# The output accumulators are opened inside the tail schedule, the tail is reordered, and the count of finished down products is re-based

A Trainium2 kernel in raw Bass, reviewed for correctness before it was run.

## The reference

~~~python
import numpy as np
import jax
import jax.numpy as jnp
def _softmax(x, axis=-1):
    return jax.nn.softmax(x, axis=axis)
def _gelu(x):
    return jax.nn.gelu(x, approximate=True)
def _silu(x):
    return jax.nn.silu(x)
def _sigmoid(x):
    return jax.nn.sigmoid(x)
def _layernorm(x, axis=-1, eps=1e-05):
    m = jnp.mean(x, axis=axis, keepdims=True)
    v = jnp.var(x, axis=axis, keepdims=True)
    return (x - m) / jnp.sqrt(v + eps)
def _scatter_add(tgt, idx, src, axis=0):
    return tgt.at[idx].add(src)
def _segment_sum(src, seg, n):
    return jax.ops.segment_sum(src, seg, n)
kernel_name = 'mk_vit_tower_d1_tok_img512_r4_31053d'
def setup_inputs(seed: int=0):
    np.random.seed(seed)
    _w = jnp.asarray
    def _rec_inputs():
        import jax
        import jax.numpy as jnp
        _rk = jax.random.key(seed)
        x = -0.000356955 + 1 * jax.random.normal(jax.random.fold_in(_rk, 1), (32, 3, 112, 112), jnp.float32)
        return x
    x = _rec_inputs()
    def _L0_tok_setup():
        import jax, jax.numpy as jnp
        import numpy as np
        IMG = 112
        P = 16
        C = 3
        D = 128
        DC = 8
        DS = 4
        NH = IMG // P
        NPATCH = NH * NH
        PDIM = C * P * P
        BATCH = 32
        EPS = 1e-05
        key = jax.random.key(seed)
        ks = jax.random.split(key, 10)
        def lin(k, fan_in, shape):
            bound = 1.0 / np.sqrt(fan_in)
            return jax.random.uniform(k, shape, jnp.float32, -bound, bound)
        return {'images': jax.random.normal(ks[0], (BATCH, C, IMG, IMG), jnp.float32), 'W_patch': lin(ks[1], PDIM, (PDIM, D)), 'b_patch': jnp.zeros((D,), jnp.float32), 'pos_embed': jax.random.normal(ks[2], (1, NPATCH, D), jnp.float32) * 0.02, 'W_coord': lin(ks[3], D, (D, DC)), 'b_coord': jnp.zeros((DC,), jnp.float32), 'W_spinor': lin(ks[4], D, (D, DS)), 'b_spinor': jnp.zeros((DS,), jnp.float32), 'W_embed': lin(ks[5], DC, (DC, D)), 'b_embed': jnp.zeros((D,), jnp.float32), 'ln_gamma': jnp.ones((D,), jnp.float32), 'ln_beta': jnp.zeros((D,), jnp.float32), 'W_out': lin(ks[6], D, (D, D)), 'b_out': jnp.zeros((D,), jnp.float32)}
    _L0_tok_all = _L0_tok_setup()
    _L0_tok_in = {k: v for k, v in _L0_tok_all.items() if k in ('W_patch', 'b_patch', 'pos_embed', 'W_coord', 'b_coord', 'W_spinor', 'b_spinor', 'W_embed', 'b_embed', 'ln_gamma', 'ln_beta', 'W_out', 'b_out')}
    del _L0_tok_all
    def _L0_attn_setup():
        import jax, jax.numpy as jnp
        import numpy as np
        D_MODEL = 128
        N_HEADS = 8
        HEAD_DIM = D_MODEL // N_HEADS
        WINDOW = 5
        def _ocr_pattern_mask(S, dtype):
            idx = jnp.arange(S)
            band = jnp.abs(idx[:, None] - idx[None, :]) <= WINDOW
            return jnp.where(band, jnp.asarray(0.1, dtype), jnp.asarray(0.0, dtype))
        key = jax.random.key(seed)
        ks = jax.random.split(key, 12)
        B, S = (4, 512)
        x = jax.random.normal(ks[0], (B, S, D_MODEL), dtype=jnp.float32)
        ocr_context = jax.random.randint(ks[1], (B, S), 0, 100, dtype=jnp.int64)
        scale = 0.02
        Wq = jax.random.normal(ks[2], (D_MODEL, D_MODEL), dtype=jnp.float32) * scale
        bq = jax.random.normal(ks[3], (D_MODEL,), dtype=jnp.float32) * scale
        Wk = jax.random.normal(ks[4], (D_MODEL, D_MODEL), dtype=jnp.float32) * scale
        bk = jax.random.normal(ks[5], (D_MODEL,), dtype=jnp.float32) * scale
        Wv = jax.random.normal(ks[6], (D_MODEL, D_MODEL), dtype=jnp.float32) * scale
        bv = jax.random.normal(ks[7], (D_MODEL,), dtype=jnp.float32) * scale
        Wo = jax.random.normal(ks[8], (D_MODEL, D_MODEL), dtype=jnp.float32) * scale
        bo = jax.random.normal(ks[9], (D_MODEL,), dtype=jnp.float32) * scale
        ocr_bias = jax.random.normal(ks[10], (D_MODEL,), dtype=jnp.float32)
        return {'x': x, 'ocr_context': ocr_context, 'Wq': Wq, 'bq': bq, 'Wk': Wk, 'bk': bk, 'Wv': Wv, 'bv': bv, 'Wo': Wo, 'bo': bo, 'ocr_bias': ocr_bias}
    _L0_attn_all = _L0_attn_setup()
    _L0_attn_in = {k: v for k, v in _L0_attn_all.items() if k in ('ocr_context', 'Wq', 'bq', 'Wk', 'bk', 'Wv', 'bv', 'Wo', 'bo', 'ocr_bias')}
    del _L0_attn_all
    def _L0_ffn_setup():
        import jax, jax.numpy as jnp
        import numpy as np
        TOP_K = 6
        CAP_FACTOR = 2.0
        key = jax.random.key(seed)
        ks = jax.random.split(key, 9)
        B, S, D, F, E, SH = (4, 512, 128, 64, 64, 2)
        return {'x': jax.random.normal(ks[0], (B, S, D), jnp.float32), 'router_w': jax.random.normal(ks[1], (E, D), jnp.float32) * 0.02, 'bias': jnp.zeros((E,), jnp.float32), 'shared_w_gate': jax.random.normal(ks[2], (SH, F, D), jnp.float32) * 0.02, 'shared_w_up': jax.random.normal(ks[3], (SH, F, D), jnp.float32) * 0.02, 'shared_w_down': jax.random.normal(ks[4], (SH, D, F), jnp.float32) * 0.02, 'w_gate': jax.random.normal(ks[5], (E, F, D), jnp.float32) * 0.02, 'w_up': jax.random.normal(ks[6], (E, F, D), jnp.float32) * 0.02, 'w_down': jax.random.normal(ks[7], (E, D, F), jnp.float32) * 0.02}
    _L0_ffn_all = _L0_ffn_setup()
    _L0_ffn_in = {k: v for k, v in _L0_ffn_all.items() if k in ('router_w', 'bias', 'shared_w_gate', 'shared_w_up', 'shared_w_down', 'w_gate', 'w_up', 'w_down')}
    del _L0_ffn_all
    return {'x': x, 'L0_tok_W_patch': _L0_tok_in['W_patch'], 'L0_tok_b_patch': _L0_tok_in['b_patch'], 'L0_tok_pos_embed': _L0_tok_in['pos_embed'], 'L0_tok_W_coord': _L0_tok_in['W_coord'], 'L0_tok_b_coord': _L0_tok_in['b_coord'], 'L0_tok_W_spinor': _L0_tok_in['W_spinor'], 'L0_tok_b_spinor': _L0_tok_in['b_spinor'], 'L0_tok_W_embed': _L0_tok_in['W_embed'], 'L0_tok_b_embed': _L0_tok_in['b_embed'], 'L0_tok_ln_gamma': _L0_tok_in['ln_gamma'], 'L0_tok_ln_beta': _L0_tok_in['ln_beta'], 'L0_tok_W_out': _L0_tok_in['W_out'], 'L0_tok_b_out': _L0_tok_in['b_out'], 'L0_attn_ocr_context': _L0_attn_in['ocr_context'], 'L0_attn_Wq': _L0_attn_in['Wq'], 'L0_attn_bq': _L0_attn_in['bq'], 'L0_attn_Wk': _L0_attn_in['Wk'], 'L0_attn_bk': _L0_attn_in['bk'], 'L0_attn_Wv': _L0_attn_in['Wv'], 'L0_attn_bv': _L0_attn_in['bv'], 'L0_attn_Wo': _L0_attn_in['Wo'], 'L0_attn_bo': _L0_attn_in['bo'], 'L0_attn_ocr_bias': _L0_attn_in['ocr_bias'], 'L0_ffn_router_w': _L0_ffn_in['router_w'], 'L0_ffn_bias': _L0_ffn_in['bias'], 'L0_ffn_shared_w_gate': _L0_ffn_in['shared_w_gate'], 'L0_ffn_shared_w_up': _L0_ffn_in['shared_w_up'], 'L0_ffn_shared_w_down': _L0_ffn_in['shared_w_down'], 'L0_ffn_w_gate': _L0_ffn_in['w_gate'], 'L0_ffn_w_up': _L0_ffn_in['w_up'], 'L0_ffn_w_down': _L0_ffn_in['w_down']}
def reference(x, L0_tok_W_patch, L0_tok_b_patch, L0_tok_pos_embed, L0_tok_W_coord, L0_tok_b_coord, L0_tok_W_spinor, L0_tok_b_spinor, L0_tok_W_embed, L0_tok_b_embed, L0_tok_ln_gamma, L0_tok_ln_beta, L0_tok_W_out, L0_tok_b_out, L0_attn_ocr_context, L0_attn_Wq, L0_attn_bq, L0_attn_Wk, L0_attn_bk, L0_attn_Wv, L0_attn_bv, L0_attn_Wo, L0_attn_bo, L0_attn_ocr_bias, L0_ffn_router_w, L0_ffn_bias, L0_ffn_shared_w_gate, L0_ffn_shared_w_up, L0_ffn_shared_w_down, L0_ffn_w_gate, L0_ffn_w_up, L0_ffn_w_down):
    import jax
    import jax.numpy as jnp
    def _L0_tok_ref(images, W_patch, b_patch, pos_embed, W_coord, b_coord, W_spinor, b_spinor, W_embed, b_embed, ln_gamma, ln_beta, W_out, b_out):
        import jax, jax.numpy as jnp
        import numpy as np
        IMG = 112
        P = 16
        C = 3
        D = 128
        DC = 8
        DS = 4
        NH = IMG // P
        NPATCH = NH * NH
        PDIM = C * P * P
        BATCH = 32
        EPS = 1e-05
        B = images.shape[0]
        patches = images.reshape(B, C, NH, P, NH, P)
        patches = patches.transpose(0, 2, 4, 1, 3, 5).reshape(B, NPATCH, PDIM)
        x = patches @ W_patch + b_patch + pos_embed
        coords = x @ W_coord + b_coord
        spinor = x @ W_spinor + b_spinor
        K0 = jnp.sum(spinor * spinor, axis=-1)
        x_manifold = coords @ W_embed + b_embed
        x_enh = x_manifold * K0[..., None] + x
        mu = jnp.mean(x_enh, axis=-1, keepdims=True)
        var = jnp.mean(jnp.square(x_enh - mu), axis=-1, keepdims=True)
        x_norm = (x_enh - mu) * jax.lax.rsqrt(var + EPS) * ln_gamma + ln_beta
        return x_norm @ W_out + b_out
    def _L0_attn_ref(x, ocr_context, Wq, bq, Wk, bk, Wv, bv, Wo, bo, ocr_bias):
        import jax, jax.numpy as jnp
        import numpy as np
        D_MODEL = 128
        N_HEADS = 8
        HEAD_DIM = D_MODEL // N_HEADS
        WINDOW = 5
        def _ocr_pattern_mask(S, dtype):
            idx = jnp.arange(S)
            band = jnp.abs(idx[:, None] - idx[None, :]) <= WINDOW
            return jnp.where(band, jnp.asarray(0.1, dtype), jnp.asarray(0.0, dtype))
        B, S, D = x.shape
        H, hd = (N_HEADS, HEAD_DIM)
        q = (x @ Wq.T + bq).reshape(B, S, H, hd)
        k = (x @ Wk.T + bk).reshape(B, S, H, hd)
        v = (x @ Wv.T + bv).reshape(B, S, H, hd)
        q = q + ocr_bias.reshape(H, hd)
        scores = jnp.einsum('bqhd,bkhd->bhqk', q, k) / np.sqrt(hd).astype(x.dtype)
        scores = scores + _ocr_pattern_mask(S, scores.dtype)
        attn = jax.nn.softmax(scores, axis=-1)
        out = jnp.einsum('bhqk,bkhd->bqhd', attn, v).reshape(B, S, D)
        return out @ Wo.T + bo
    def _L0_ffn_ref(x, router_w, bias, shared_w_gate, shared_w_up, shared_w_down, w_gate, w_up, w_down):
        import jax, jax.numpy as jnp
        import numpy as np
        TOP_K = 6
        CAP_FACTOR = 2.0
        B, S, D = x.shape
        E = router_w.shape[0]
        K = TOP_K
        N = B * S
        C = max(1, int(N * K * CAP_FACTOR / E))
        router_logits = jnp.einsum('bsd,ed->bse', x, router_w) + bias
        hg = jnp.einsum('bsd,efd->bsef', x, shared_w_gate)
        hu = jnp.einsum('bsd,efd->bsef', x, shared_w_up)
        shared_out = jnp.einsum('bsef,edf->bsd', jax.nn.silu(hg) * hu, shared_w_down)
        shared_out = shared_out / shared_w_gate.shape[0]
        router_probs = jax.nn.softmax(router_logits, axis=-1)
        topk_p, topk_i = jax.lax.top_k(router_probs, K)
        topk_p = topk_p / (jnp.sum(topk_p, axis=-1, keepdims=True) + 1e-09)
        x_flat = x.reshape(N, D)
        flat_e = topk_i.reshape(-1)
        flat_g = topk_p.reshape(-1)
        token_ids = jnp.repeat(jnp.arange(N), K)
        order = jnp.argsort(flat_e)
        se = flat_e[order]
        st = token_ids[order]
        sg = flat_g[order]
        M = se.shape[0]
        pos = jnp.arange(M)
        is_first = jnp.concatenate([jnp.ones((1,), bool), se[1:] != se[:-1]])
        group_starts = jax.lax.cummax(pos * is_first.astype(pos.dtype))
        slot = pos - group_starts
        valid = slot < C
        safe_slot = jnp.where(valid, slot, C)
        expert_in = jnp.zeros((E, C + 1, D), x.dtype).at[se, safe_slot].set(x_flat[st])
        expert_gate = jnp.zeros((E, C + 1), x.dtype).at[se, safe_slot].set(sg)
        expert_tok = jnp.full((E, C + 1), N, jnp.int32).at[se, safe_slot].set(st.astype(jnp.int32))
        expert_mask = jnp.zeros((E, C + 1), bool).at[se, safe_slot].set(valid)
        expert_in = expert_in[:, :C]
        expert_gate = expert_gate[:, :C]
        expert_tok = expert_tok[:, :C]
        expert_mask = expert_mask[:, :C]
        hg = jnp.einsum('ecd,efd->ecf', expert_in, w_gate)
        hu = jnp.einsum('ecd,efd->ecf', expert_in, w_up)
        expert_out = jnp.einsum('ecf,edf->ecd', jax.nn.silu(hg) * hu, w_down)
        fm = expert_mask.reshape(-1)
        dst = jnp.where(fm, expert_tok.reshape(-1), N)
        fg = jnp.where(fm, expert_gate.reshape(-1), jnp.zeros((), x.dtype))
        sparse = jax.ops.segment_sum(fg[:, None] * expert_out.reshape(-1, D), dst, num_segments=N + 1)[:N]
        return shared_out + sparse.reshape(B, S, D)
    h = _L0_tok_ref(x, L0_tok_W_patch, L0_tok_b_patch, L0_tok_pos_embed, L0_tok_W_coord, L0_tok_b_coord, L0_tok_W_spinor, L0_tok_b_spinor, L0_tok_W_embed, L0_tok_b_embed, L0_tok_ln_gamma, L0_tok_ln_beta, L0_tok_W_out, L0_tok_b_out)
    h = h + _L0_attn_ref(_layernorm(h, axis=-1), L0_attn_ocr_context, L0_attn_Wq, L0_attn_bq, L0_attn_Wk, L0_attn_bk, L0_attn_Wv, L0_attn_bv, L0_attn_Wo, L0_attn_bo, L0_attn_ocr_bias)
    h = h + _L0_ffn_ref(_layernorm(h, axis=-1), L0_ffn_router_w, L0_ffn_bias, L0_ffn_shared_w_gate, L0_ffn_shared_w_up, L0_ffn_shared_w_down, L0_ffn_w_gate, L0_ffn_w_up, L0_ffn_w_down)
    return h
_drawn_inputs = setup_inputs
def setup_inputs(seed=0):
    import zlib
    import numpy as np
    out = dict(_drawn_inputs(seed))
    spreads = {'L0_tok_b_patch': (0.0, 0.1),
     'L0_tok_b_coord': (0.0, 0.1),
     'L0_tok_b_spinor': (0.0, 0.1),
     'L0_tok_b_embed': (0.0, 0.1),
     'L0_tok_ln_gamma': (1.0, 0.2),
     'L0_tok_ln_beta': (0.0, 0.1),
     'L0_tok_b_out': (0.0, 0.1),
     'L0_ffn_bias': (0.0, 0.8)}
    factors = {'L0_attn_Wq': 8.0,
     'L0_attn_bq': 8.0,
     'L0_attn_Wk': 8.0,
     'L0_attn_bk': 8.0,
     'L0_attn_bv': 7.944,
     'L0_attn_ocr_bias': 8.0,
     'L0_ffn_router_w': 8.0,
     'L0_ffn_shared_w_gate': 8.0,
     'L0_ffn_shared_w_up': 8.0,
     'L0_ffn_shared_w_down': 8.0,
     'L0_ffn_w_gate': 8.0,
     'L0_ffn_w_up': 8.0,
     'L0_ffn_w_down': 8.0}
    for name, (base, spread) in spreads.items():
        noise = np.random.default_rng([zlib.crc32(name.encode()), seed]).standard_normal(out[name].shape)
        drawn = base * np.exp(spread * noise) if base else spread * noise
        out[name] = jnp.asarray(drawn.astype(out[name].dtype))
    for name, factor in factors.items():
        out[name] = (out[name] * factor).astype(out[name].dtype)
    return out
~~~

## The kernel before

This version passed the check below.

Parts that the change does not touch are left out, as marked.

~~~python
from contextlib import ExitStack
import numpy as np
import concourse.bass as bass
from concourse import mybir
F32 = mybir.dt.float32
F32R = mybir.dt.float32r
ACT = mybir.ActivationFunctionType
ALU = mybir.AluOpType
AX_X = mybir.AxisListType.X
P = 128
IMAGES, CHANNELS, IMG, PATCH = 32, 3, 112, 16
GRID = IMG // PATCH
SEQ = GRID * GRID
N = IMAGES * SEQ
KT = CHANNELS * PATCH * PATCH // P
DC, DS = 8, 4
HEADS, HD = 8, 16
HP = HEADS // 2
WINDOW = 5
E, FF, TOPK, SHARED = 64, 64, 6, 2
CAPACITY = max(1, int(N * TOPK * 2.0 / E))
EPS = 1e-5
CH = 4
CI = IMAGES // CH
CW = CI * SEQ
PW = 2 * SEQ
PAIRS = IMAGES // 2
TILES = CW // PW
QW = 64
XP = E // 2
LAG = 3
SENTINEL = -3.0e38
W_SPINCO, W_OUT, W_Q, W_K, W_V, W_O, W_ROUTER, W_EMBED = 0, 40, 168, 296, 424, 552, 1064, 1128
V0 = W_EMBED + 128
CO_AT = 32
(V_PATCH, V_EMBED, V_GAMMA, V_BETA, V_OUT, V_BQ, V_BK, V_OCR, V_BO, V_COORD, V_SPIN,
 V_BV) = range(V0, V0 + 12)
W_POS = V0 + 13
W_RBIAS = W_POS + SEQ
WCOLS = W_RBIAS + E
C_IDENT, C_CENTER, C_MEAN, C_ONES, C_BANDQ = 0, 128, 256, 384, 512
C_BANDK, C_PARITY, C_IMAGE, C_EPS = 640, 640 + CW, 642 + CW, 644 + CW
C_HP = C_EPS + 1
CCOLS = C_HP + HP
def build(nc, patches, w_patch, weights, consts, experts, gate_scratch, out):
    ctx = ExitStack()
    with ctx:
        def sb(name, shape, dt=F32):
            return ctx.enter_context(nc.sbuf_tensor(name, shape, dt))
        def sem(name):
            return ctx.enter_context(nc.semaphore(name))
# ... lines 52 to 116 left out
        bank = [ctx.enter_context(nc.psum_tensor(f"bank{i}", [P, 512], F32)) for i in range(8)]
# ... lines 118 to 143 left out
        scores_mm, smax_ready, sshift_ready, probs_ready, ssum_ready, rsum_ready = (
            sem("scores_mm"), sem("smax_ready"), sem("sshift_ready"), sem("probs_ready"), sem("ssum_ready"), sem("rsum_ready"))
        pT_mm, probsT_ready, o_mm, onorm_ready, oT_mm, oT_ready, proj_mm, h2_ready = (
            sem("pT_mm"), sem("probsT_ready"), sem("o_mm"), sem("onorm_ready"), sem("oT_mm"), sem("oT_ready"), sem("proj_mm"), sem("h2_ready"))
        x2h_ready, x2l_ready = sem("x2h_ready"), sem("x2l_ready")
        logits_mm, logits_ready = sem("logits_mm"), sem("logits_ready")
        top8_ready, lshift_ready, top6_ready, marked_ready, chosen_ready, lexp_ready, lsel_ready, lsum_step = (
            sem("top8_ready"), sem("lshift_ready"), sem("top6_ready"), sem("marked_ready"), sem("chosen_ready"), sem("lexp_ready"),
            sem("lsel_ready"), sem("lsum_step"))
        gsel_ready, gT_mm, gT_ready, rank_ready, gateT_ready, gate_stored = (
            sem("gsel_ready"), sem("gT_mm"), sem("gT_ready"), sem("rank_ready"), sem("gateT_ready"), sem("gate_stored"))
        s_wraw = [sem(f"expert_in{s}") for s in range(2)]
        s_gfirst = [sem(f"first_gates_in{c}") for c in range(CH)]
        s_gbc = [sem(f"gates_in{s}") for s in range(2)]
        wgu_high, wgu_low, wd_high, wd_low = sem("wgu_high"), sem("wgu_low"), sem("wd_high"), sem("wd_low")
        hidh_ready, hidl_ready = sem("hidh_ready"), sem("hidl_ready")
        gu_mm, actg_ready, prod_ready, hid_ready, down_mm = sem("gu_mm"), sem("actg_ready"), sem("prod_ready"), sem("hid_ready"), sem("down_mm")
        result_ready, s_out = sem("result_ready"), sem("out_stored")
        def w(a, n, rows=P):
            return wts[0:rows, a:a + n]
        def c_(a, n, rows=P):
            return cst[0:rows, a:a + n]
        ident = c_(C_IDENT, P)
        x2flat, x2hflat, x2lflat = (a[:, :, :].rearrange("p a b -> p (a b)") for a in (x2, x2h, x2l))
        qflat, kflat = qT[:, :, :].rearrange("p a b -> p (a b)"), kT[:, :, :].rearrange("p a b -> p (a b)")
        chunk = [slice(c * CW, (c + 1) * CW) for c in range(CH)]
        def bcast(ap, axis, count):
            ap = ap.unsqueeze(axis)
            shape = list(ap.shape)
            shape[axis] = count
            return ap.to_broadcast(shape)
        def waves(stages):
            return [(n - c, c) for n in range(stages + CH - 1) for c in reversed(range(CH)) if 0 <= n - c < stages]
        TOK_STAGES = 11
        TAIL = (("attend", PAIRS), ("attend", PAIRS + 1), ("project", 3), ("logits", 1), ("centre", 3), ("variance", 3), ("choose", 0),
                ("logits", 2), ("gate_up", 0), ("choose", 1), ("norm", 3), ("logits", 3), ("choose", 2), ("scale", 0), ("gate_up", 1), ("gates", 0),
                ("choose", 3), ("scale", 1), ("hidden", 0), ("admit", 0), ("gates", 1), ("scale", 2), ("hidden", 1), ("scale", 3), ("gate_up", 2),
                ("gates", 2), ("admit", 1), ("hidden", 2), ("gates", 3), ("admit", 2), ("gate_up", 3), ("admit", 3), ("hidden", 3))
        def tail(stages):
            for name, c in TAIL:
                if name in stages:
                    stages[name](c)
        block = ctx.enter_context(nc.Block())
        @block.sync
        def _(sp):
            sp.dma_start(wpatch[:, :, :], w_patch).then_inc(s_wpatch, 16)
            sp.dma_start(pat[:, :, chunk[0]], patches[:, :, chunk[0]]).then_inc(s_pat[0], 16)
            sp.dma_start(wts[:, :], weights).then_inc(s_weights, 16)
            sp.dma_start(cst[:, :], consts).then_inc(s_consts, 16)
            for c in range(1, CH):
                sp.dma_start(pat[:, :, chunk[c]], patches[:, :, chunk[c]]).then_inc(s_pat[c], 16)
            for s in range(2):
                sp.dma_start(wraw[:, s, :], experts[s]).then_inc(s_wraw[s], 16)
            for c in range(CH):
                sp.wait_ge(gateT_ready, c + 1)
                sp.dma_start(gate_scratch[:, chunk[c]], gateT[:, c, :]).then_inc(gate_stored, 16)
                sp.wait_ge(gate_stored, 16 * (c + 1))
                for j in range(2):
                    sp.dma_start(gbc[:, j, chunk[c]], bcast(gate_scratch[2 * j:2 * j + 2, chunk[c]], 1, FF)).then_inc(s_gfirst[c], 16)
            def load_gates(j, s):
                sp.dma_start(gbc[:, s, :], bcast(gate_scratch[bass.ds(2 * j, 2), :], 1, FF)).then_inc(s_gbc[s], 16)
# ... lines 205 to 212 left out
            refill_weights(3, 1)
            with sp.Fori(0, (XP - 4) // 2) as r:
                q = 2 + 2 * r
                for v in range(2):
# ... lines 217 to 222 left out
            for c in range(CH):
                sp.wait_ge(result_ready, c + 1)
                sp.dma_start(out[:, chunk[c]], result[:, c, :]).then_inc(s_out, 16)
            sp.wait_ge(s_out, 16 * CH)
        @block.tensor
        def _(pe):
# ... lines 229 to 240 left out
            def spinors_coordinates(c):
# ... lines 242 to 246 left out
                pe.wait_ge(x0_ready, c + 1)
                pe.matmul(bB[c][0:CO_AT + DC, 0:CW], w(W_SPINCO, CO_AT + DC), x0[:, c, :], start=True, stop=True).then_inc(cs_mm, 1)
            def manifold(c):
                pe.wait_ge(spinco_ready, c + 1)
                pe.matmul(bA[c][:, 0:CW], w(W_EMBED, P, DC), coords[:, c, :], start=True, stop=True)
                pe.matmul(bB[c][:, 0:CW], c_(C_ONES, P, DS), spin2[:, c, :], start=True, stop=True).then_inc(man_mm, 1)
            def centre(n, c, src, ready):
                pe.wait_ge(ready, c + 1)
                pe.matmul(bA[c][:, 0:CW], c_(C_CENTER, P), src, start=True, stop=True).then_inc(cen_mm[n], 1)
            def variance(n, c):
                pe.wait_ge(sq_ready[n], c + 1)
                pe.matmul(bB[c][:, 0:CW], c_(C_MEAN, P), sq[:, c, :], start=True, stop=True).then_inc(var_mm[n], 1)
            def tokenizer_out(c):
                pe.wait_ge(norm_ready[0], c + 1)
                pe.matmul(bB[c][:, 0:CW], w(W_OUT, P), ynorm[:, c, :], start=True, stop=True).then_inc(h1_mm, 1)
            def queries_keys(c):
                pe.wait_ge(norm_ready[1], c + 1)
                pe.matmul(bA[c][:, 0:CW], w(W_Q, P), xn[:, chunk[c]], start=True, stop=True)
                pe.matmul(bB[c][:, 0:CW], w(W_K, P), xn[:, chunk[c]], start=True, stop=True).then_inc(qk_mm, 1)
            stages = (patch_product, spinors_coordinates, manifold, lambda c: centre(0, c, xenh[:, c, :], xenh_ready),
                      lambda c: variance(0, c), None, tokenizer_out, lambda c: centre(1, c, h1[:, chunk[c]], h1_ready),
# ... lines 268 to 271 left out
            def project_v(j, s, n):
                pe.wait_ge(xpair_ready, j + 1)
                if n >= 1:
                    pe.wait_ge(vdiag_ready, j)
                pe.matmul(b_v[0:PW, 0:P], xpair[:, s, :], w(W_V, P), start=True, stop=True).then_inc(v_mm, 1)
            def scores(j, s, n):
                pe.wait_ge(qdiag_ready, j + 1)
# ... lines 279 to 286 left out
            def transpose_probs(j, s, n):
                pe.wait_ge(probs_ready, j + 1)
                if n >= 1:
                    pe.wait_ge(probsT_ready, j)
                for hp in range(HP):
                    last = pe.transpose(b_pT[0:PW, hp * P:(hp + 1) * P], probs[:, s, hp, :, :].rearrange("p a b -> p (a b)"), ident)
                last.then_inc(pT_mm, 1)
            def weigh_values(j, s, n):
                pe.wait_ge(probsT_ready, j + 1)
                pe.wait_ge(vdiag_ready, j + 1)
                if n >= 1:
# ... lines 298 to 302 left out
            def transpose_out(j, s, n):
                pe.wait_ge(onorm_ready, j + 1)
                if n >= 1:
                    pe.wait_ge(oT_ready, j)
                pe.transpose(b_oT[:, 0:P], onorm[:, s, :], ident).then_inc(oT_mm, 1)
            def project_out(c):
                pe.wait_ge(oT_ready, TILES * (c + 1))
                for m in range(2):
# ... lines 311 to 313 left out
                last.then_inc(proj_mm, 1)
            def attend(j, n, between=None):
                if n < PAIRS:
                    scores(j, n % 2, n)
# ... lines 318 to 329 left out
            pe.wait_ge(band_ready, 2)
            def centre_out(c):
                pe.wait_ge(h2_ready, c + 1)
                pe.matmul(b_cen[:, 0:CW], c_(C_CENTER, P), h2[:, bass.ds(c * CW, CW)], start=True, stop=True).then_inc(cen_mm[2], 1)
            def variance_out(c):
                pe.wait_ge(sq_ready[2], c + 1)
                pe.matmul(b_var[:, 0:CW], c_(C_MEAN, P), sq[:, 0, :], start=True, stop=True).then_inc(var_mm[2], 1)
            for n in range(TILES):
                attend(n, n)
            with pe.Fori(0, CH - 1) as r:
                for u in range(TILES):
# ... lines 341 to 343 left out
                    if u == 2:
                        variance_out(r)
            def router_logits(c):
                pe.wait_ge(norm_ready[2], c + 1)
                if c == 0:
                    pe.wait_ge(vdiag_ready, PAIRS)
                else:
                    pe.wait_ge(logits_ready, c)
# ... lines 352 to 355 left out
                last.then_inc(logits_mm, 1)
            def gates_by_expert(c):
                pe.wait_ge(gsel_ready, c + 1)
                if c < 2:
                    pe.wait_ge(oT_ready, PAIRS)
                else:
                    pe.wait_ge(gT_ready, c - 1)
                    pe.wait_ge(rank_ready, c - 1)
                for t in range(TILES):
                    last = pe.transpose(b_gT[c % 2][:, t * PW:(t + 1) * PW], gsel[:, c, t, :], c_(C_IDENT, PW, PW))
                last.then_inc(gT_mm, 1)
            def gate_up(k, p, c, hs, first=False):
                g, u = b_gu[c % 2]
                if c == 0:
                    pe.wait_ge(wgu_low, p + 1)
                if not first:
                    pe.wait_ge(prod_ready, k - 1)
                for b, a in ((g, 0), (u, P)):
                    pe.matmul(b[:, 0:CW], wh[:, hs, a:a + P], x2h[:, c, :], start=True, stop=False)
                    pe.matmul(b[:, 0:CW], wh[:, hs, a:a + P], x2l[:, c, :], start=False, stop=False)
                    last = pe.matmul(b[:, 0:CW], wl[:, hs, a:a + P], x2h[:, c, :], start=False, stop=True)
                last.then_inc(gu_mm, 1)
            def down(k, p, c, hs):
                if c == 0:
                    pe.wait_ge(wd_low, p + 1)
                pe.wait_ge(hidl_ready, k + 1)
                a = 2 * P
                for x, y in ((wh, hidh), (wh, hidl), (wl, hidh)):
                    last = pe.matmul(b_sum[c][:, 0:CW], x[:, hs, a:a + P], y[:, c, :], start=False, stop=True, skip_group_check=True)
                last.then_inc(down_mm, 1)
            def shared_gate_up(c):
                if c == 1:
                    pe.wait_ge(logits_ready, CH)
                pe.wait_ge(x2l_ready, c + 1)
                gate_up(c, 0, c, 0, first=(c < 2))
            tail({"logits": router_logits, "attend": lambda n: attend(n, n, (lambda: router_logits(0)) if n == PAIRS else None), "project": project_out, "centre": centre_out,
                  "variance": variance_out, "gates": gates_by_expert,
                  "gate_up": shared_gate_up})
            pe.wait_ge(gT_ready, CH)
            pe.wait_ge(rank_ready, CH)
            for c in range(CH):
                pe.matmul(b_sum[c][:, 0:CW], ident, h2[:, chunk[c]], start=True, stop=True)
            for c in range(CH - LAG):
                down(c, 0, c, 0)
            with pe.Fori(0, XP // 2) as r:
                for v in range(2):
                    p = 2 * r + (v + 1)
                    for c in range(CH):
                        gate_up(CH * p + c, p, c, (v + 1) % 2)
                        back = c - LAG
                        if back < 0:
                            down(CH * p + back, p - 1, back + CH, v)
                        else:
                            down(CH * p + back, p, back, (v + 1) % 2)
            for c in range(CH - LAG, CH):
                down(CH * XP + c, XP, c, XP % 2)
        @block.scalar
        def _(act):
            act.preload_act_table_set("natural_log_exp_and_others")
            act.wait_ge(s_weights, 16)
            act.wait_ge(s_consts, 16)
            def take_spinco(c):
                act.wait_ge(cs_mm, c + 1)
# ... lines 419 to 426 left out
            def deviation(n, c):
                act.wait_ge(var_mm[n], c + 1)
                act.activation(logvar[:, c, :], bB[c][:, 0:CW], ACT.Ln, bias=c_(C_EPS, 1), scale=2.0).then_inc(logvar_ready[n], 1)
                act.wait_ge(logvar_ready[n], c + 1)
                act.activation(rstd[:, c, :], logvar[:, c, :], ACT.Exp, scale=-0.5).then_inc(rstd_ready[n], 1)
            def take_h1(c):
                if c == 0:
                    act.wait_ge(bias_ready, 2)
                act.wait_ge(h1_mm, c + 1)
                act.activation(h1[:, chunk[c]], bB[c][:, 0:CW], ACT.Identity, bias=btok[:, :]).then_inc(h1_ready, 1)
            def take_q(c):
                if c == 0:
                    act.wait_ge(qbias_ready, 1)
                act.wait_ge(qk_mm, c + 1)
                act.activation(qT[:, c, :], bA[c][:, 0:CW], ACT.Identity, bias=qbias[:, :], scale=1.0 / HD ** 0.5).then_inc(q_ready, 1)
            stages = (None, take_spinco, take_manifold, lambda c: squares(0, c), lambda c: deviation(0, c), None, take_h1,
                      lambda c: squares(1, c), lambda c: deviation(1, c), None, take_q)
            for k, c in waves(TOK_STAGES):
                if stages[k]:
                    stages[k](c)
            def split_gate_up(p, hs, first=False):
                act.wait_ge(s_wraw[hs], 8 * (p - hs) + 16)
                if not first:
                    act.wait_ge(gu_mm, CH * (p - 1))
                act.activation(wh[:, hs, 0:2 * P], wraw[:, hs, 0:2 * P], ACT.Copy).then_inc(wgu_high, 1)
            def split_down(p, hs, first=False):
                if not first:
                    act.wait_ge(down_mm, CH * (p - 1))
                act.activation(wh[:, hs, 2 * P:3 * P], wraw[:, hs, 2 * P:3 * P], ACT.Copy).then_inc(wd_high, 1)
            for p in range(2):
                split_gate_up(p, p, True)
                split_down(p, p, True)
            def take_probsT(j, s, n):
                act.wait_ge(pT_mm, j + 1)
                if n >= 2:
                    act.wait_ge(o_mm, j - 1)
                act.activation(probsT[:, s, :], b_pT[0:PW, :], ACT.Identity).then_inc(probsT_ready, 1)
            def exponentials(j, s, n):
                act.wait_ge(sshift_ready, j + 1)
                if n >= 2:
                    act.wait_ge(pT_mm, j - 1)
                    act.wait_ge(ssum_ready, j - 1)
                act.activation(probs[:, s, :, :, :].rearrange("p a b c -> p (a b c)"), sshift[:, s, :], ACT.Exp).then_inc(probs_ready, 1)
            def take_v(j, s, n):
                act.wait_ge(v_mm, j + 1)
                if n >= 2:
                    act.wait_ge(o_mm, j - 1)
                for t in range(2):
                    last = act.activation(vdiag[:, s, :, t, :], b_v[0:PW, 0:P].rearrange("p (a b) -> p a b", a=HP), ACT.Copy, scale=c_(C_IMAGE + t, 1, PW))
                last.then_inc(vdiag_ready, 1)
            def take_oT(j, n):
                act.wait_ge(oT_mm, j + 1)
                act.activation(oT[:, :, n % TILES, :], b_oT[:, 0:P].rearrange("p (t q) -> p t q", t=2)[:, :, 0:SEQ], ACT.Identity).then_inc(oT_ready, 1)
            def attend(j, n, between=None):
                if 1 <= n <= PAIRS:
                    take_probsT(j - 1, (n - 1) % 2, n - 1)
                if between:
                    between()
                if n < PAIRS:
                    exponentials(j, n % 2, n)
                    take_v(j, n % 2, n)
# ... lines 488 to 492 left out
            def deviation_out(c):
                act.wait_ge(var_mm[2], c + 1)
                act.activation(logvar[:, 0, :], b_var[:, 0:CW], ACT.Ln, bias=c_(C_EPS, 1), scale=2.0).then_inc(logvar_ready[2], 1)
                act.wait_ge(logvar_ready[2], c + 1)
                act.activation(rstd[:, 0, :], logvar[:, 0, :], ACT.Exp, scale=-0.5).then_inc(rstd_ready[2], 1)
                act.wait_ge(rstd_ready[2], c + 1)
                act.activation(rstd2[:, 0, :], rstd[:, 0, :], ACT.Square).then_inc(rstd2_ready[2], 1)
            def upper_x(c):
                at = bass.ds(c * CW, CW)
                act.wait_ge(norm_ready[2], c + 1)
                act.activation(x2hflat[:, at], x2flat[:, at], ACT.Copy).then_inc(x2h_ready, 1)
            for n in range(TILES):
                attend(n, n)
            with act.Fori(0, CH - 1) as r:
                for u in range(TILES):
                    if u == 2:
                        act.wait_ge(proj_mm, r + 1)
                    attend(TILES * r + (TILES + u), TILES + u, (lambda: squares_out(r)) if u == 2 else None)
                    if u == 2:
                        deviation_out(r)
                    if u == 3:
                        upper_x(r)
            def take_logits(c):
                act.wait_ge(logits_mm, c + 1)
                act.activation(logits[:, c, :, 0:E], b_logits[0:PW, 0:TILES * E].rearrange("p (a b) -> p a b", a=TILES), ACT.Identity).then_inc(logits_ready, 1)
            def exponentials_logits(c):
                act.wait_ge(lshift_ready, c + 1)
                act.activation(lexp[:, c, :, :], lsel[:, c, :, :], ACT.Exp).then_inc(lexp_ready, 1)
            def take_gT(c):
                act.wait_ge(gT_mm, c + 1)
                act.activation(gT[:, c, :], b_gT[c % 2][E:2 * E, 0:CW], ACT.Identity).then_inc(gT_ready, 1)
            def silu(k, c, first=False):
                act.wait_ge(gu_mm, k + 1)
                if not first:
                    act.wait_ge(prod_ready, k - 1)
                act.activation(act_g[:, c % 2, :], b_gu[c % 2][0][:, 0:CW], ACT.Silu).then_inc(actg_ready, 1)
            def high(k, c, first=False):
                act.wait_ge(hid_ready, k + 1)
                if not first:
                    act.wait_ge(down_mm, k - CH + 1)
                act.activation(hidh[:, c, :], hid[:, c % 2, :], ACT.Copy).then_inc(hidh_ready, 1)
            def shared_hidden(c):
                silu(c, c, c < 2)
                if c:
                    high(c - 1, c - 1, True)
            tail({"logits": take_logits, "attend": lambda n: attend(n, n, (lambda: take_logits(0)) if n == PAIRS else None), "centre": squares_out, "choose": exponentials_logits,
                  "variance": deviation_out, "norm": upper_x, "gates": take_gT,
                  "hidden": shared_hidden})
            def expert_turns(p, hs, last=False):
                for c in range(CH):
                    silu(CH * p + c, c)
                    high(CH * p + (c - 1), (c - 1) % CH)
                    if not last:
                        if c == 1:
                            split_gate_up(p + 1, 1 - hs)
                        if c == 3:
                            split_down(p + 1, 1 - hs)
            with act.Fori(0, XP // 2 - 1) as r:
                for v in range(2):
                    expert_turns(2 * r + (v + 1), 1 - v)
            expert_turns(XP - 1, 1)
            expert_turns(XP, 0, last=True)
            high(CH * XP + CH - 1, CH - 1)
        @block.vector
        def _(dve):
            dve.wait_ge(s_weights, 16)
            dve.tensor_scalar(posb[:, :], w(W_POS, SEQ), w(V_PATCH, 1), None, ALU.add).then_inc(posb_ready, 1)
            dve.tensor_tensor(bq1[:, :], w(V_BQ, 1), w(V_OCR, 1), ALU.add).then_inc(bq1_ready, 1)
            dve.wait_ge(s_consts, 16)
            dve.tensor_copy(bandq[:, :], c_(C_BANDQ, P, PW)).then_inc(band_ready, 1)
            dve.tensor_copy(bandk[:, :], c_(C_BANDK, CW, PW)).then_inc(band_ready, 1)
            dve.wait_ge(bq1_ready, 1)
            dve.tensor_scalar(qbias[:, :], bq1[:, :], 1.0 / HD ** 0.5, None, ALU.mult).then_inc(qbias_ready, 1)
            def embed(c):
                if c == 0:
# ... lines 568 to 575 left out
            def enhance(c):
# ... lines 577 to 579 left out
                dve.tensor_tensor(xenh[:, c, :], xmk[:, c, :], x0[:, c, :], ALU.add).then_inc(xenh_ready, 1)
            def norm(n, c, out, gamma=None):
                dve.wait_ge(rstd2_ready[n], c + 1)
                dve.scalar_tensor_tensor(rstd2[:, c, :], bB[c][:, 0:CW], EPS / 2, rstd2[:, c, :], ALU.add, ALU.mult).then_inc(refine_step[n], 1)
# ... lines 584 to 586 left out
                if gamma is None:
                    dve.tensor_tensor(out, bA[c][:, 0:CW], rstd[:, c, :], ALU.mult).then_inc(norm_ready[n], 1)
                else:
                    dve.scalar_tensor_tensor(out, bA[c][:, 0:CW], gamma, rstd[:, c, :], ALU.mult, ALU.mult).then_inc(norm_ready[n], 1)
            def take_k(c):
                dve.wait_ge(qk_mm, c + 1)
                dve.tensor_scalar(kT[:, c, :], bB[c][:, 0:CW], w(V_BK, 1), None, ALU.add).then_inc(k_ready, 1)
            stages = (embed, None, enhance, None, None, lambda c: norm(0, c, ynorm[:, c, :], w(V_GAMMA, 1)), None, None, None, lambda c: norm(1, c, xn[:, chunk[c]]), take_k)
            for k, c in waves(TOK_STAGES):
# ... lines 596 to 622 left out
            def residual(c):
                dve.wait_ge(proj_mm, c + 1)
                at = bass.ds(c * CW, CW)
                dve.scalar_tensor_tensor(h2[:, at], b_proj[:, 0:CW], bproj[:, :], h1[:, at], ALU.add, ALU.add).then_inc(h2_ready, 1)
            def attend(j, n):
                if n >= 2:
                    take_o(j - 2, n % 2, n - 2)
# ... lines 630 to 633 left out
            def norm_out(c):
# ... lines 635 to 638 left out
                dve.wait_ge(refine_step[2], 2 * c + 2)
                dve.tensor_tensor(x2flat[:, bass.ds(c * CW, CW)], b_cen[:, 0:CW], rstd[:, 0, :], ALU.mult).then_inc(norm_ready[2], 1)
            for n in range(TILES):
                attend(n, n)
            with dve.Fori(0, CH - 1) as r:
                for u in range(TILES):
# ... lines 645 to 647 left out
                    if u == 3:
                        norm_out(r)
            def choose(c):
                if c == 0:
                    dve.wait_ge(pads_ready, 4)
# ... lines 653 to 659 left out
                for t in range(TILES):
                    last = dve.match_replace(marked[:, c, t, :], top6[:, c, t, :], logits[:, c, t, :], -1.0e38)
                last.then_inc(marked_ready, 1)
                dve.wait_ge(marked_ready, c + 1)
                dve.tensor_tensor(gsel[:, c, :, 0:E], logits[:, c, :, 0:E], marked[:, c, :, 0:E], ALU.not_equal).then_inc(chosen_ready, 1)
            def gate_scale(c):
                dve.wait_ge(lsel_ready, c + 1)
                dve.tensor_reduce(lsum[:, c, 0:2, :].rearrange("p a b -> p (a b)"), lboth[:, c, :, :, :].rearrange("p a b e -> p (a b) e"), AX_X, ALU.add).then_inc(lsum_step, 1)
                dve.wait_ge(lsum_step, 3 * c + 1)
                dve.scalar_tensor_tensor(lsum[:, c, 2, :], lsum[:, c, 0, :], 1e-9, lsum[:, c, 1, :], ALU.mult, ALU.add).then_inc(lsum_step, 1)
                dve.wait_ge(lsum_step, 3 * c + 2)
                dve.reciprocal(lsum[:, c, 3, :], lsum[:, c, 2, :]).then_inc(lsum_step, 1)
            def admit(c):
                dve.wait_ge(gT_mm, c + 1)
                if c:
                    dve.wait_ge(rank_ready, c)
                dve.tensor_tensor_scan(rank[:, c, :], ones_row[:, :], b_gT[c % 2][0:E, 0:CW], rank[:, c - 1, CW - 1:CW] if c else 0.0,
                                       ALU.mult, ALU.add).then_inc(rank_ready, 1)
                dve.wait_ge(rank_ready, c + 1)
                dve.wait_ge(gT_ready, c + 1)
                dve.scalar_tensor_tensor(gateT[:, c, :], rank[:, c, :], float(CAPACITY), gT[:, c, :], ALU.is_le, ALU.mult).then_inc(gateT_ready, 1)
            def times_up(k, c, first=False):
                dve.wait_ge(actg_ready, k + 1)
                if not first:
                    dve.wait_ge(hid_ready, k - 1)
                dve.tensor_tensor(prod[:, c % 2, :], b_gu[c % 2][1][:, 0:CW], act_g[:, c % 2, :], ALU.mult).then_inc(prod_ready, 1)
            def low(k, c, first=False):
                dve.wait_ge(hidh_ready, k + 1)
                if not first:
                    dve.wait_ge(down_mm, k - CH + 1)
                dve.tensor_tensor(hidl[:, c, :], hid[:, c % 2, :], hidh[:, c, :].bitcast(F32), ALU.subtract).then_inc(hidl_ready, 1)
            def shared_hidden(c):
                times_up(c, c, c < 2)
                if c:
                    low(c - 1, c - 1, True)
            tail({"attend": lambda n: attend(n, n), "project": residual, "norm": norm_out, "choose": choose, "scale": gate_scale, "admit": admit,
                  "hidden": shared_hidden})
            def expert_turns(p):
                for c in range(CH):
                    times_up(CH * p + c, c)
                    low(CH * p + (c - 1), (c - 1) % CH)
            with dve.Fori(0, XP) as r:
                expert_turns(r + 1)
            low(CH * XP + CH - 1, CH - 1)
            for c in range(CH):
                dve.wait_ge(down_mm, CH * XP + c + 1)
                dve.tensor_copy(result[:, c, :], b_sum[c][:, 0:CW]).then_inc(result_ready, 1)
        @block.gpsimd
        def _(pool):
            pool.memset(qdiag[:, :, :, :, :], 0.0).then_inc(pads_ready, 1)
            pool.memset(logits[:, :, :, E:E + 2], SENTINEL).then_inc(pads_ready, 1)
            pool.memset(top6[:, :, :, TOPK:8], SENTINEL).then_inc(pads_ready, 1)
            pool.memset(ones_row[:, :], 1.0).then_inc(pads_ready, 1)
            pool.memset(half[:, :], 1.0 / SHARED).then_inc(half_ready, 1)
            def square(n, c):
                pool.wait_ge(rstd_ready[n], c + 1)
                pool.tensor_tensor(rstd2[:, c, :], rstd[:, c, :], rstd[:, c, :], ALU.mult).then_inc(rstd2_ready[n], 1)
            stages = (None, None, None, None, lambda c: square(0, c), None, None, None, lambda c: square(1, c), None, None)
            for k, c in waves(TOK_STAGES):
                if stages[k]:
                    stages[k](c)
            def fetch_tokens(j, s, n):
                if n >= 2:
                    pool.wait_ge(v_mm, j - 1)
                pool.tensor_copy(xpair[:, s, :], xn[:, bass.ds(j * PW, PW)]).then_inc(xpair_ready, 1)
            def fetch_q(j, s, n):
                if n >= 2:
# ... lines 727 to 731 left out
                k = kflat[:, bass.ds(j * PW, PW)].rearrange("p (a b) -> p a b", a=2)
                pool.tensor_tensor(khead[:, s, :, :, :], bcast(k, 2, HP), bcast(bcast(c_(C_HP, HP), 1, 2), 3, SEQ),
                                   ALU.mult).then_inc(khead_ready, 1)
            def fetch(j, n):
                fetch_q(j, n % 2, n)
                fetch_k(j, n % 2, n)
                fetch_tokens(j, n % 2, n)
            pool.wait_ge(s_consts, 16)
            pool.wait_ge(pads_ready, 1)
            pool.wait_ge(q_ready, CH)
            pool.wait_ge(k_ready, CH)
            for n in range(TILES + 2):
                fetch(n, n)
            def split_gate_up(p, hs, first=False):
                pool.wait_ge(wgu_high, p + 1)
                if not first:
                    pool.wait_ge(gu_mm, CH * (p - 1))
                pool.tensor_tensor(wl[:, hs, 0:2 * P], wraw[:, hs, 0:2 * P], wh[:, hs, 0:2 * P].bitcast(F32), ALU.subtract).then_inc(wgu_low, 1)
            def split_down(p, hs, first=False):
                pool.wait_ge(wd_high, p + 1)
                if not first:
                    pool.wait_ge(down_mm, CH * (p - 1))
                pool.tensor_tensor(wl[:, hs, 2 * P:], wraw[:, hs, 2 * P:], wh[:, hs, 2 * P:].bitcast(F32), ALU.subtract).then_inc(wd_low, 1)
            for p in range(2):
                split_gate_up(p, p, True)
                split_down(p, p, True)
            def lower_x(c):
                at = bass.ds(c * CW, CW)
                pool.wait_ge(x2h_ready, c + 1)
                pool.tensor_tensor(x2lflat[:, at], x2flat[:, at], x2hflat[:, at].bitcast(F32), ALU.subtract).then_inc(x2l_ready, 1)
            with pool.Fori(0, CH - 2) as r:
                for u in range(TILES):
                    fetch(TILES * r + (TILES + 2 + u), TILES + u)
                lower_x(r)
            for n in range(PAIRS - 2, PAIRS):
                fetch(n, n)
            lower_x(CH - 2)
            def chosen_exp(c):
                pool.wait_ge(logits_ready, c + 1)
                pool.wait_ge(top8_ready, c + 1)
                pool.tensor_tensor(lsel[:, c, :, :], logits[:, c, :, 0:E], bcast(top8[:, c, :, 0], 2, E), ALU.subtract).then_inc(lshift_ready, 1)
                pool.wait_ge(lexp_ready, c + 1)
                pool.wait_ge(chosen_ready, c + 1)
                pool.tensor_tensor(lsel[:, c, :, :], lexp[:, c, :, :], gsel[:, c, :, 0:E], ALU.mult).then_inc(lsel_ready, 1)
            def gates(c):
                pool.wait_ge(lsum_step, 3 * (c + 1))
                pool.tensor_tensor(gsel[:, c, :, E:2 * E], lsel[:, c, :, :], bcast(lsum[:, c, 3, :], 2, E), ALU.mult).then_inc(gsel_ready, 1)
# ... lines 779 to 804 left out
def _constants():
# ... lines 806 to 815 left out
    for r, part in enumerate((high, tenth - high)):
        for t in range(2):
            c[r * SEQ:(r + 1) * SEQ, C_BANDQ + t * QW:C_BANDQ + t * QW + SEQ] = eye * part
        c[r * SEQ:(r + 1) * SEQ, C_BANDK:C_BANDK + CW] = np.tile(band, (1, HEADS))
# ... lines 820 to 830 left out
def kernel(**inputs):
# ... lines 832 to 854 left out
    args = [nc.dram_tensor(k, v.shape, F32, kind="ExternalInput").ap() for k, v in arrays.items()]
    args.append(nc.dram_tensor("gate_scratch", (E, N), F32, kind="Internal").ap())
    args.append(nc.dram_tensor("out", (P, N), F32, kind="ExternalOutput").ap())
# ... lines 858 to 861 left out
~~~

## The change

The four matmuls that seed the output accumulators with the residual `h2` used to run after the whole tail, behind the last routing step. They become a tail stage, `sum`, so that each runs as soon as its own PSUM bank is free. Each seed also counts on `down_mm`, so every wait on that semaphore moves up by `CH`. The routing, gate and shared-expert stages are reordered around the new stage so that the tensor engine idles less before the expert loop.

~~~diff
--- before.py
+++ after.py
@@ -174,12 +174,13 @@
             return ap.to_broadcast(shape)
         def waves(stages):
             return [(n - c, c) for n in range(stages + CH - 1) for c in reversed(range(CH)) if 0 <= n - c < stages]
         TOK_STAGES = 11
-        TAIL = (("attend", PAIRS), ("attend", PAIRS + 1), ("project", 3), ("logits", 1), ("centre", 3), ("variance", 3), ("choose", 0),
-                ("logits", 2), ("gate_up", 0), ("choose", 1), ("norm", 3), ("logits", 3), ("choose", 2), ("scale", 0), ("gate_up", 1), ("gates", 0),
-                ("choose", 3), ("scale", 1), ("hidden", 0), ("admit", 0), ("gates", 1), ("scale", 2), ("hidden", 1), ("scale", 3), ("gate_up", 2),
-                ("gates", 2), ("admit", 1), ("hidden", 2), ("gates", 3), ("admit", 2), ("gate_up", 3), ("admit", 3), ("hidden", 3))
+        TAIL = (("attend", PAIRS), ("attend", PAIRS + 1), ("project", 3), ("logits", 1), ("centre", 3), ("variance", 3),
+                ("choose", 0), ("logits", 2), ("gate_up", 0), ("sum", 0), ("choose", 1), ("norm", 3), ("logits", 3), ("choose", 2),
+                ("scale", 0), ("gate_up", 1), ("sum", 3), ("choose", 3), ("scale", 1), ("gates", 0), ("scale", 2), ("gates", 1),
+                ("admit", 0), ("hidden", 0), ("scale", 3), ("hidden", 1), ("gates", 2), ("gate_up", 2), ("admit", 1), ("gates", 3),
+                ("sum", 1), ("hidden", 2), ("admit", 2), ("gate_up", 3), ("sum", 2), ("admit", 3), ("hidden", 3))
         def tail(stages):
             for name, c in TAIL:
                 if name in stages:
                     stages[name](c)
@@ -387,15 +388,20 @@
                 if c == 1:
                     pe.wait_ge(logits_ready, CH)
                 pe.wait_ge(x2l_ready, c + 1)
                 gate_up(c, 0, c, 0, first=(c < 2))
-            tail({"logits": router_logits, "attend": lambda n: attend(n, n, (lambda: router_logits(0)) if n == PAIRS else None), "project": project_out, "centre": centre_out,
-                  "variance": variance_out, "gates": gates_by_expert,
-                  "gate_up": shared_gate_up})
-            pe.wait_ge(gT_ready, CH)
-            pe.wait_ge(rank_ready, CH)
-            for c in range(CH):
-                pe.matmul(b_sum[c][:, 0:CW], ident, h2[:, chunk[c]], start=True, stop=True)
+            def start_sum(c):
+                if c == 0:
+                    pe.wait_ge(probsT_ready, PAIRS)
+                elif c == CH - 1:
+                    pe.wait_ge(norm_ready[2], CH)
+                else:
+                    pe.wait_ge(gT_ready, CH - 2 + c)
+                    pe.wait_ge(rank_ready, CH - 2 + c)
+                pe.matmul(b_sum[c][:, 0:CW], ident, h2[:, chunk[c]], start=True, stop=True).then_inc(down_mm, 1)
+            tail({"logits": router_logits, "attend": lambda n: attend(n, n, (lambda: router_logits(0)) if n == PAIRS else None),
+                  "project": project_out, "centre": centre_out, "variance": variance_out, "gates": gates_by_expert,
+                  "gate_up": shared_gate_up, "sum": start_sum})
             for c in range(CH - LAG):
                 down(c, 0, c, 0)
             with pe.Fori(0, XP // 2) as r:
                 for v in range(2):
@@ -450,9 +456,9 @@
                     act.wait_ge(gu_mm, CH * (p - 1))
                 act.activation(wh[:, hs, 0:2 * P], wraw[:, hs, 0:2 * P], ACT.Copy).then_inc(wgu_high, 1)
             def split_down(p, hs, first=False):
                 if not first:
-                    act.wait_ge(down_mm, CH * (p - 1))
+                    act.wait_ge(down_mm, CH * p)
                 act.activation(wh[:, hs, 2 * P:3 * P], wraw[:, hs, 2 * P:3 * P], ACT.Copy).then_inc(wd_high, 1)
             for p in range(2):
                 split_gate_up(p, p, True)
                 split_down(p, p, True)
@@ -528,9 +534,9 @@
                 act.activation(act_g[:, c % 2, :], b_gu[c % 2][0][:, 0:CW], ACT.Silu).then_inc(actg_ready, 1)
             def high(k, c, first=False):
                 act.wait_ge(hid_ready, k + 1)
                 if not first:
-                    act.wait_ge(down_mm, k - CH + 1)
+                    act.wait_ge(down_mm, k + 1)
                 act.activation(hidh[:, c, :], hid[:, c % 2, :], ACT.Copy).then_inc(hidh_ready, 1)
             def shared_hidden(c):
                 silu(c, c, c < 2)
                 if c:
@@ -685,9 +691,9 @@
                 dve.tensor_tensor(prod[:, c % 2, :], b_gu[c % 2][1][:, 0:CW], act_g[:, c % 2, :], ALU.mult).then_inc(prod_ready, 1)
             def low(k, c, first=False):
                 dve.wait_ge(hidh_ready, k + 1)
                 if not first:
-                    dve.wait_ge(down_mm, k - CH + 1)
+                    dve.wait_ge(down_mm, k + 1)
                 dve.tensor_tensor(hidl[:, c, :], hid[:, c % 2, :], hidh[:, c, :].bitcast(F32), ALU.subtract).then_inc(hidl_ready, 1)
             def shared_hidden(c):
                 times_up(c, c, c < 2)
                 if c:
@@ -701,9 +707,9 @@
             with dve.Fori(0, XP) as r:
                 expert_turns(r + 1)
             low(CH * XP + CH - 1, CH - 1)
             for c in range(CH):
-                dve.wait_ge(down_mm, CH * XP + c + 1)
+                dve.wait_ge(down_mm, CH * (XP + 1) + c + 1)
                 dve.tensor_copy(result[:, c, :], b_sum[c][:, 0:CW]).then_inc(result_ready, 1)
         @block.gpsimd
         def _(pool):
             pool.memset(qdiag[:, :, :, :, :], 0.0).then_inc(pads_ready, 1)
@@ -749,9 +755,9 @@
                 pool.tensor_tensor(wl[:, hs, 0:2 * P], wraw[:, hs, 0:2 * P], wh[:, hs, 0:2 * P].bitcast(F32), ALU.subtract).then_inc(wgu_low, 1)
             def split_down(p, hs, first=False):
                 pool.wait_ge(wd_high, p + 1)
                 if not first:
-                    pool.wait_ge(down_mm, CH * (p - 1))
+                    pool.wait_ge(down_mm, CH * p)
                 pool.tensor_tensor(wl[:, hs, 2 * P:], wraw[:, hs, 2 * P:], wh[:, hs, 2 * P:].bitcast(F32), ALU.subtract).then_inc(wd_low, 1)
             for p in range(2):
                 split_gate_up(p, p, True)
                 split_down(p, p, True)
~~~

## The check

The check is the build for the chip, then a run in the instruction-level simulator with its race detector on. The run must end, and the outputs must be finite and agree with the reference within bounds. The ways it can end:

A. it passes
B. a data race: two accesses to the same memory (SBUF, PSUM or DRAM) that nothing orders, a PSUM bank conflict among them
C. a semaphore race: a wait that different increments can meet, or an increment or clear that is not ordered with a wait and can change what the wait sees
D. deadlock or hang: instructions wait on each other for ever, whether the build finds the cycle, the simulator stops, or the run times out
E. NaN or inf turns up in an output or on the way
F. wrong values: finite, but they differ from the reference by more than the check allows
G. a read of memory that was never written or still holds another tile's data, or an access out of bounds
H. the build refuses the kernel: no space, an operand or instruction that the hardware rules do not allow, or a check of the builder such as low-precision accumulation
I. the chip stops the program with an error

## The review, before the run

**Banks of the early seeds (least trusted).** The bank assignment is not shown, so the waits must carry the argument. `b_sum` and `b_gu` are live together in the expert loop and need 4 + 4 of the 8 banks, so they cover every bank. The old order ran `gate_up` 1 before `gates` 1, so `b_gT` must lie in `b_sum`.

- `start_sum(0)` waits `probsT_ready >= 16`, which frees `b_pT`. At that point PE has also passed `oT_ready 16` and `h2_ready 4`. Apart from the two banks of `gate_up` 0, only the centre, variance and logits banks and the future `b_gT` banks are still unavailable.
- `start_sum(3)` waits `norm_ready[2] >= 4`. `norm_out(3)` is the last reader of `b_cen` and `b_var`, and `router_logits(3)` already waited for the same value.
- `start_sum(1)` waits for `gT_ready` and `rank_ready` at `CH - 2 + 1` = 3, so `take_gT(2)` and the scan of `admit(2)` are done. Both read `b_gT[0]`, and no later `gates` uses that bank.
- `start_sum(2)` waits for 4 on both, the last readers of `b_gT[1]`.

This is right if `b_sum[1]`, `b_sum[2]` are `b_gT[0]`, `b_gT[1]`. The per-index counts and the order 0, 3, 1, 2 fit only that mapping. A swapped pair would race.

**PSUM bits.** The Trainium skill's PSUM page says a starting matmul clears the bits of its whole bank in the quadrants it writes. Under the mapping above, nothing else writes a seeded bank before `down` accumulates with `start=False`.

**`down_mm` counts.** Only PE increments it, in program order. After the four seeds, down product k brings it to k + 5.
- `high(k)` and `low(k)` need product k-4, which gives k + 1: matches `k + 1`.
- `split_down(p)` needs products up to 4p - 5, which gives 4p: matches `CH * p` on both ACT and Pool.
- The result copy needs product 128 + c, which gives 133 + c: matches `CH * (XP + 1) + c + 1`.
- The first non-first call, `high(3)`, now needs 4, meaning all seeds. It follows `silu(4)`, which needs `gate_up(4)`, which PE issues after the tail.

The hidden sync code refills `wraw` and `gbc`, and the hidden Pool code writes `hid`. None of these buffers is read by a down product, so no unshifted `down_mm` wait is expected there.

**Deadlock.** PE, ACT, DVE and Pool walk the same `TAIL`, so only waits on later entries matter. There are two.
- `sum` 1 waits for `admit` 2, two places later. DVE first runs `hidden` 2, which needs `gu_mm >= 3`; `gate_up` 2 is ahead of `sum` 1 on PE. ACT first passes `gates` 3, whose transpose is also ahead. `high(1)` needs Pool's second hidden product, which depends on `times_up(1)`.
- `sum` 2 waits for `admit` 3, which needs from other engines only `gT_mm 4` and `gT_ready 4`, both from earlier entries.

The other moved entries look backwards:
- `gates` 2 needs `admit` 0, and `gates` 3 needs `admit` 1.
- Each `gates` follows its `scale`: 15 before 20, 19 before 22, 21 before 27, 25 before 30.
- `gate_up` 2 needs `prod_ready 1`, from `hidden` 0.

**Schedule contents.** All old entries survive, and each stage name except `sum` still runs in ascending c. Cumulative counts such as `gT_mm`, `lsum_step` and `rank_ready` keep their meaning.

**Buffers.** `gsel`, `lsel`, `lsum`, `gT`, `rank` and `gateT` are indexed by c, so moving `scale`, `gates` and `admit` shares nothing. The two-slot `act_g`, `prod` and `hid` keep their waits. ACT and DVE may read one `b_gT` bank together, but in partitions 64–127 and 0–63, which are different quadrants, as before.

**Reads of `h2`.** `centre_out(3)` waits `h2_ready 4` before any seed, and nothing shown writes `h2` afterwards.

**Numerics and build.** The operands, dtypes and accumulation order per bank are unchanged. An increment on an fp32 matmul is already used by `cen_mm`.

Chances: A 0.87, B 0.04, C 0.02, D 0.03, E 0.005, F 0.02, G 0.005, H 0.005, I 0.005.

Forecast: A

## The result

The version passed the check.

## Which parts matter

Each of these was run through the same check:

- the change without its part at lines 391 to 397 (from `tail({"logits": router_logits, "attend": lambda n: attend(n, n, (lambd`) of the kernel before: deadlocked ("DeadlockException: Deadlock detected! / simulate(): machine quiescent with 12 timeline(s) still parked — deadlock: /   core 0 I-1054: parked on SemWait { wait: SyncWait { sync_type: semaphore, id: 207, ant_name: Some("down_mm"), wait_mode: sem_ge_reg, wait_value: None, wait_reg: Some("Activation_tmp_1043") }, receive_overhead_ns: 8 }")
- the change without its part at lines 454 to 454 (from `act.wait_ge(down_mm, CH * (p - 1))`) of the kernel before: passed the check
- the change without its part at lines 705 to 753 (from `dve.wait_ge(down_mm, CH * XP + c + 1)`) of the kernel before: failed with a data race ("PsumBankConflict: PSUM bank conflict (core 0): DVE READ(bank4) and the earlier PE WRITE(bank4) both use PSUM bank 4, partitions 0-31, and nothing orders them: the earlier instruction is PE instruction #1518 and engine DVE is only synchronized with PE instructions through #1515. Two engines may not access one 2048-byte PSUM bank within the same 32-partition quadrant at the same time, reads included and whether or not their bytes overlap (here partitions 0-127 on PE and 0-127 on DVE): the bank is one single-ported RAM per partition and the hardware does no")

## Why

**The seeds must count.** `start_sum` ends its matmul with `.then_inc(down_mm, 1)`, so four increments come before any down product. Only PE raises `down_mm`, in program order, so product k leaves it at k + 5.

The run that kept the old seed code shows the dependence. There `down_mm` starts at 0 while the waits stay raised, and the run deadlocked with a wait on `down_mm` against an Activation register. Counting the code places it as follows.

- PE runs `down` 0 before its `Fori`. The first trip then runs `gate_up` 4, `down` 1, `gate_up` 5, `down` 2, `gate_up` 6, `down` 3.
- ACT runs `silu` 4, then `high` 3, which waits `down_mm` ≥ 4.
- DVE runs `times_up` 4, then `low` 3, which waits `hidh_ready` ≥ 4, raised by `high` 3.
- After `down` 2, `down_mm` is 3. `down` 3 waits `hidl_ready` ≥ 4, raised by `low` 3.

So ACT stands at `high` 3 waiting for PE's `down` 3. PE waits for DVE's `low` 3, and DVE waits for ACT's `high` 3. The message does not print the register's value, so naming `high` 3 rests on this count. With the seeds counted, `down_mm` is already past 4 there.

**The result copy must move with them.** `dve.wait_ge(down_mm, CH * (XP + 1) + c + 1)` is 133 + c, which product 128 + c meets. The old value, 129 + c, would now be met by product 124 + c, the same chunk one expert pair earlier.

The run that left out lines 705 to 753 failed with a PSUM conflict: a DVE read of bank 4 against a PE write, with DVE synchronized only through an earlier PE instruction. That part also holds Pool's `split_down` wait. The message concerns DVE and PE only, so it does not decide Pool's line.

**One raised wait is redundant.** The run without the change to ACT's `split_down` passed, and the code explains it. `split_down(p + 1)` overwrites a slot last read by product 4p − 1. In the same turn ACT has already passed `silu(4p + 3)`, which waits for `gate_up(4p + 3)`. PE issues that after `down(4p − 1)`, in the step c = 2. The order holds without `down_mm`.

By the same reasoning, Pool's copy is covered by `pool.wait_ge(wd_high, p + 1)`, because ACT's `split_down` is itself ordered. The waits in `high` and `low` are covered by the `silu` of the same or an earlier turn. Those three were not run alone.

**The early seeds' banks.** `start_sum` waits before each seed. PE has already waited for the values of seeds 0 and 3 by then: `weigh_values` of the last pair waits for `probsT_ready` 16, and `router_logits(3)` waits for `norm_ready[2]` 4. The waits of seeds 1 and 2 ask for more than any earlier wait shown on PE.
- Seed 0 follows `probsT_ready` 16.
- Seed 3 follows `norm_ready[2]` 4, after the `b_cen` read in `norm_out(3)`.
- Seeds 1 and 2 follow `gT_ready` and `rank_ready` at 3 and 4, after ACT's and DVE's reads of `b_gT`.

A threshold of 2 for seed 1 would let it overwrite `b_gT[0]` before `admit` 2 reads it, if that is its bank (not run). The passing run found no conflict. The bank assignment is not printed and no run dropped one of these waits, so the need for those of seeds 1 and 2 rests on the inferred mapping.

**The reordered tail.** `sum` 1 waits for `admit` 2, two entries later, and `sum` 2 for `admit` 3, one later. Neither needs PE work beyond the waiting seed: `gate_up` 2 and `gates` 3 precede `sum` 1 on PE. Moving `sum` 1 ahead of `gates` 2 would make PE wait on its own later transpose (not run).

## On a chip

The simulator pass does not settle the accuracy of the chip's activation tables: the Trainium skill's ScalarE page gives `Exp` a budget of 400 ULP, and a small error in a logit might change an expert choice. The choice part is inference from the code, and no chip run is shown.

## The review in hindsight

The deciding step was the count "After the four seeds, down product k brings it to k + 5", checked against every printed wait. Two runs bear it out. The remark that `high(3)` "now needs 4, meaning all seeds" names the wait where, by counting, the run with uncounted seeds sticks. The value 133 + c is the one whose older form raced on a PSUM bank.

The review shows that each raised wait has the right value, and does not ask which of them are needed ("matches `CH * p` on both ACT and Pool"). The run with ACT's `split_down` wait unraised passed, because the preceding `silu` already orders ACT behind `down(4p − 1)`. Comparing PE's sequence in the step c = 2 with ACT's in c = 3 would have shown this. The forecast did not depend on it.

The bank argument was rightly stated as conditional ("This is right if"). The pass is consistent with that mapping but does not print it.

## What to carry to other kernels

When an extra instruction starts to count on a semaphore, re-base every wait on that semaphore that is meant for a later increment, and recount the first and last use of each. Here, raised waits without the extra increments deadlocked, and an unraised final wait let a read meet a PSUM bank still being written. A wait left unraised is harmless only where something else already gives the order, as the wait in a preceding `silu` did for one of them. Show that order from the engines' sequences and do not assume it.
